# A change to a kernel

A Trainium2 kernel in raw Bass. Each change is traced through the code before it is run; then its result is given, and at the end why.

## The inputs

From the reference program:

~~~python
kernel_name = 'mk_seq_preln_d1_jaxref_r8_f3d498'
_drawn_inputs = setup_inputs
def setup_inputs(seed: int=0):
    np.random.seed(seed)
    _w = jnp.asarray
    def _L0_attn_setup():
        import jax, jax.numpy as jnp
        import numpy as np
        DIM_IN, DIM_K, DIM_V, N_QUERY = (128, 128, 128, 8)
        def _kaiming_uniform(key, shape):
            fan_in = shape[-2] if len(shape) > 1 else shape[-1]
            gain = 1.0 / np.sqrt(3.0)
            bound = gain * np.sqrt(3.0 / fan_in)
            return jax.random.uniform(key, shape, jnp.float32, -bound, bound)
        key = jax.random.key(seed)
        kx, kq, kk, kv, ko = jax.random.split(key, 5)
        x = jax.random.normal(kx, (4, 256, DIM_IN), dtype=jnp.float32)
        proj_q = _kaiming_uniform(kq, (N_QUERY, DIM_IN, DIM_K))
        proj_k = _kaiming_uniform(kk, (DIM_IN, DIM_K))
        proj_v = _kaiming_uniform(kv, (DIM_IN, DIM_V))
        proj_o = _kaiming_uniform(ko, (N_QUERY, DIM_IN, DIM_V))
        return {'x': x, 'proj_q': proj_q, 'proj_k': proj_k, 'proj_v': proj_v, 'proj_o': proj_o}
    _L0_attn_in = _L0_attn_setup()
    def _L0_ffn_setup():
        import jax, jax.numpy as jnp
        import numpy as np
        EMBED = 128
        D_FF = 4 * EMBED
        N_EXPERTS = 8
        TOP_K = 2
        B, S = (2, 128)
        key = jax.random.key(seed)
        ks = jax.random.split(key, 10)
        sc_d = 1.0 / np.sqrt(EMBED)
        sc_h = 1.0 / np.sqrt(D_FF)
        return {'inputs': jax.random.normal(ks[0], (B, S, EMBED), jnp.float32), 'rw1': jax.random.normal(ks[1], (EMBED, D_FF), jnp.float32) * sc_d, 'rb1': jnp.zeros((D_FF,), jnp.float32), 'rw2': jax.random.normal(ks[2], (D_FF, N_EXPERTS), jnp.float32) * sc_h, 'rb2': jnp.zeros((N_EXPERTS,), jnp.float32), 'W1': jax.random.normal(ks[3], (N_EXPERTS, EMBED, D_FF), jnp.float32) * sc_d, 'b1': jnp.zeros((N_EXPERTS, D_FF), jnp.float32), 'W2': jax.random.normal(ks[4], (N_EXPERTS, D_FF, EMBED), jnp.float32) * sc_h, 'b2': jnp.zeros((N_EXPERTS, EMBED), jnp.float32)}
    _L0_ffn_in = _L0_ffn_setup()
    _d = {'L0_attn_x': _L0_attn_in['x'], 'L0_attn_proj_q': _L0_attn_in['proj_q'], 'L0_attn_proj_k': _L0_attn_in['proj_k'], 'L0_attn_proj_v': _L0_attn_in['proj_v'], 'L0_attn_proj_o': _L0_attn_in['proj_o'], 'L0_ffn_rw1': _L0_ffn_in['rw1'], 'L0_ffn_rb1': _L0_ffn_in['rb1'], 'L0_ffn_rw2': _L0_ffn_in['rw2'], 'L0_ffn_rb2': _L0_ffn_in['rb2'], 'L0_ffn_W1': _L0_ffn_in['W1'], 'L0_ffn_b1': _L0_ffn_in['b1'], 'L0_ffn_W2': _L0_ffn_in['W2'], 'L0_ffn_b2': _L0_ffn_in['b2']}
    _x0 = _d['L0_attn_x']
    _d['L0_attn_x'] = jax.random.normal(jax.random.fold_in(jax.random.key(seed), 1), (2, 2048, 128), dtype=_x0.dtype)
    del _x0
    return _d
def setup_inputs(seed=0):
    import zlib
    import numpy as np
    out = dict(_drawn_inputs(seed))
    spreads = {'L0_ffn_rb1': (0.0, 0.1),
     'L0_ffn_rb2': (0.0, 0.1),
     'L0_ffn_b1': (0.0, 0.1),
     'L0_ffn_b2': (0.0, 0.1)}
    factors = {}
    for name, (base, spread) in spreads.items():
        noise = np.random.default_rng([zlib.crc32(name.encode()), seed]).standard_normal(out[name].shape)
        drawn = base * np.exp(spread * noise) if base else spread * noise
        out[name] = jnp.asarray(drawn.astype(out[name].dtype))
    for name, factor in factors.items():
        out[name] = (out[name] * factor).astype(out[name].dtype)
    return out
~~~

## The kernel

This version passes the check below. Parts that the changes do not touch are left out, as marked.

~~~python
import numpy as np
B, N, D = 2, 2048, 128
HEADS = 8
P = 128
EPS = 1e-5
FF = 512
EXPERTS = 8
CH = 512
TPC = CH // P
TPB = N // P
CPB = N // CH
GPB = CPB * HEADS
TILES = B * TPB
CHUNKS = B * CPB
FT = FF // P
HI, LO = 0, 1
GR = 64
def attention(nc, t):
# ... lines 19 to 23 left out
    ds = bass.ds
    x_sb, ident = t["x_sb"], t["ident"]
    SP = 96
    YW = D + 2
    AHEAD = 3
    PV_LAG = 3
    AT_COPY, AT_O, AT_Y, AT_G, AT_MAX = 4, 3, 6, 10, 14
    PREP = 5
# ... lines 32 to 37 stand in the diff
            return ctx.enter_context(nc.sbuf_tensor(name, shape, dt))
        def pb(name, shape):
            return ctx.enter_context(nc.psum_tensor(name, shape, f32))
# ... lines 41 to 46 stand in the diff
        a_hl = sb("a_hl", [P, HEADS, 2, D], f32r)
        a_cur = sb("a_cur", [P, 2, 2, D], f32r)
        m_hl = sb("m_hl", [P, 2, HEADS, YW], f32r)
        bn = sb("bn", [P, TPB, 6])
        mv = sb("mv", [P, TPB, 2])
        mhalf = sb("mhalf", [P, TPB])
        rstd = sb("rstd", [P, TPB])
        xn = sb("xn", [P, TPB, D])
        val_hl = sb("val_hl", [P, B, 2, TPB, D], f32r)
        key_hl = sb("key_hl", [P, B, 2, N], f32r)
        spare = val_hl[:, B - 1, :, :, :].rearrange("p a (i h) d -> p (a i) h d", h=HEADS)
        lhs_hl, woT_hl = spare[:, 0:2, :, :], spare[:, 2:4, :, :]
        new_hi = sb("new_hi", [P, 2, CH], f32r)
        new_lo = sb("new_lo", [P, CH], f32r)
        q_hl = sb("q_hl", [P, 2, 2, CH], f32r)
# ... lines 62 to 69 stand in the diff
        st = pb("st", [P, 2, CH])
        mp = pb("mp", [P, 2, CH])
        ob = pb("ob", [P, 2, CH])
        wb = pb("wb", [P, 2, CH])
        s_x, s_w = sem("x_loaded"), sem("w_loaded")
        s_b2c, s_ffn = sem("b2_cleared"), sem("ffn_loaded")
        s_id0, s_id = sem("ident_cleared"), sem("ident_ready")
        s_mh, s_pad, s_pick = sem("mhalf_ready"), sem("pad_cleared"), sem("m_pick_ready")
# ... lines 78 to 84 stand in the diff
        s_xt, s_xhi, s_xlo = sem("xn_transposed"), sem("xT_hi"), sem("xT_lo")
        s_ac = sem("a_copied")
        s_q, s_nhi, s_nlo = sem("queries_done"), sem("new_hi_ready"), sem("new_lo_ready")
        s_chi, s_clo = sem("q_hi_copied"), sem("q_lo_copied")
        s_mp, s_mx, s_nm = sem("max_scores"), sem("tile_max"), sem("row_max")
        s_mt, s_row = sem("max_transposed"), sem("shift_in_q")
        s_st, s_hi, s_lo = sem("scores_done"), sem("exp_hi"), sem("exp_lo")
# ... lines 92 to 98 stand in the diff
            for b in range(B):
                if b > 0:
                    sp.wait_ge(s_x, 16 * b)
                sp.dma_start(x_sb[:, b * TPB:(b + 1) * TPB, :],
                             t["x"][b, :, :].rearrange("(n p) d -> p n d", p=P)).then_inc(s_x, 16)
            sp.dma_start(t["rw1_raw"][:, :], t["rw1"]).then_inc(s_ffn, 16)
            sp.dma_start(t["rw2_sb"][:, :, :], t["rw2"].rearrange("(f p) e -> p f e", p=P)).then_inc(s_ffn, 16)
            sp.dma_start(t["bias_raw"][0:EXPERTS * FT, :],
# ... lines 107 to 118 left out
        def _(pool):
            pool.memset(ident[:, :], 0.0).then_inc(s_id0, 1)
# ... lines 121 to 123 left out
            pool.affine_select(out=ident[:, :], in_=ident[:, :], compare_op=ALU.not_equal, fill=1.0,
                               base=0, pattern=[[-1, P]], channel_multiplier=1).then_inc(s_id, 1)
            pool.memset(pad[:, :, :], 0.0).then_inc(s_pad, 1)
            pool.memset(m_hl[:, :, :, D:YW].bitcast(f32), 0.0).then_inc(s_pick, 1)
            pool.wait_ge(s_mh, 1)
            def copy_a(head, parity):
                pool.tensor_copy(a_cur[:, parity, :, :].rearrange("p a n -> p (a n)"),
                                 a_hl[:, ds(head, 1), :, :].bitcast(f32)
                                 .rearrange("p h a n -> p (h a n)")).then_inc(s_ac, 1)
            def phase(G, head, parity):
                pool.wait_ge(s_q, G + 1)
                pool.sem_inc(s_pass, 1)
                copy_a(head, parity)
            def power(b):
# ... lines 138 to 147 stand in the diff
                        power(b + 1)
                    if b + 1 == B:
                        stop = min(stop, GPB - 2)
                    with pool.Fori(0, (stop - start) // 2) as i:
                        phase(b * GPB + start + i * 2, (i * 2 + start + 2) & (HEADS - 1), 0)
                        phase(b * GPB + start + i * 2 + 1, (i * 2 + start + 3) & (HEADS - 1), 1)
            pool.wait_ge(s_q, B * GPB)
        @block.scalar
        def _(act):
# ... lines 157 to 180 stand in the diff
                act.activation(new_hi[:, k % 2, :], wb[:, 0, :], ACT.Copy).then_inc(s_nhi, 1)
            def copy_q_hi(G, k):
                act.wait_ge(s_nhi, G + 1)
                act.activation(q_hl[:, k % 2, HI, :], new_hi[:, k % 2, :].bitcast(f32),
                               ACT.Copy).then_inc(s_chi, 1)
            def shift_row(G, k):
                act.wait_ge(s_mt, G + 1)
                act.activation(q_hl[SP:SP + 1, k % 2, HI, :], wb[SP:SP + 1, 1, :],
                               ACT.Copy).then_inc(s_row, 1)
            def exps(G, tile, fresh=False):
# ... lines 191 to 193 left out
                act.activation(pf[:, tile % 4, :], st[:, tile % 2, :], ACT.Exp)
                act.activation(pt_hl[:, tile % 4, HI, :], st[:, tile % 2, :], ACT.Exp).then_inc(s_hi, 1)
            def o_hi(G, p):
                act.wait_ge(s_pv, (G + 1) * TPB)
                act.activation(oT_hl[:, HI, :], ob[:, p, :], ACT.Copy).then_inc(s_ohi, 1)
            def phase(G, p, first=False, following=True, queries=True, prep=0, togo=0):
                q = 1 - p
                for s in range(TPB):
                    exps(G, s, fresh=first and s < 4)
                    if s == AT_O and not first:
                        o_hi(G - 1, q)
                    if s == AT_COPY and following:
                        copy_q_hi(G + 1, q)
                    if s == AT_G and queries:
# ... lines 208 to 221 stand in the diff
            shift_row(0, 0)
            for b in range(B):
                phase(b * GPB, 0, first=b == 0)
                with act.Fori(0, (GPB - 1 - PREP) // 2) as i:
                    phase(b * GPB + i * 2 + 1, 1)
                    phase(b * GPB + i * 2 + 2, 0)
                for togo in range(PREP, 0, -1):
                    phase((b + 1) * GPB - togo, togo % 2, following=togo > 1 or b + 1 < B,
                          queries=togo > 2 or b + 1 < B, prep=(b + 1) % B, togo=togo)
            o_hi(B * GPB - 1, 1)
        @block.vector
        def _(dve):
            def low(out, x, hi):
# ... lines 235 to 258 stand in the diff
            def copy_q_lo(G, k):
                dve.wait_ge(s_nlo, G + 1)
                dve.tensor_copy(q_hl[:, k % 2, LO, :], new_lo[:, :].bitcast(f32)).then_inc(s_clo, 1)
            def tile_max(G, k, n):
                dve.wait_ge(s_mp, G * TPB + n + 1)
                dve.tensor_reduce(mx[:, k, n // CPB, n % CPB:n % CPB + 1], mp[:, n % 2, :], AX.X,
                                  ALU.max).then_inc(s_mx, 1)
            def row_max(G, k):
                dve.wait_ge(s_mx, (G + 1) * TPB)
                dve.tensor_reduce(pad[:, :, SP], mx[:, k, :, :], AX.X, ALU.max,
                                  negate=True).then_inc(s_nm, 1)
            def exp_lo(G, tile):
                dve.wait_ge(s_hi, G * TPB + tile + 1)
                low(pt_hl[:, tile % 4, LO, :], pf[:, tile % 4, :], pt_hl[:, tile % 4, HI, :])\
                    .then_inc(s_lo, 1)
            def o_lo(G, p):
                dve.wait_ge(s_ohi, G + 1)
                low(oT_hl[:, LO, :], ob[:, p, :], oT_hl[:, HI, :]).then_inc(s_olo, 1)
            def y_add(G, tile0):
                dve.wait_ge(s_y, G + 1)
                units = wb[:, :, 0:2 * YW].rearrange("p c (u w) -> p c u w", w=YW)
                dve.reciprocal(rcp[:, :].rearrange("p (c u) -> p c u", u=2),
                               units[:, :, :, D]).then_inc(s_rcp, 1)
                dve.wait_ge(s_rcp, G + 1)
                for u in range(TPC):
                    tok = x_sb[:, ds(tile0 + u, 1), :].rearrange("p a d -> p (a d)")
                    last = dve.scalar_tensor_tensor(tok, units[:, u // 2, u % 2, 0:D],
                                                    rcp[:, u:u + 1], tok, ALU.mult, ALU.add)
                last.then_inc(s_yadd, 1)
            def stats(b, n):
                last = dve.bn_stats(bn[:, n, :], x_sb[:, b * TPB + n, :])
                if n == TPB - 1:
                    last.then_inc(s_bn, 1)
            def mean_var(b, half):
                dve.wait_ge(s_bn, b + 1)
                for n in range(half * TPB // 2, (half + 1) * TPB // 2):
                    last = dve.bn_aggr(mv[:, n, :], bn[:, n, :])
                if half == 1:
                    last.then_inc(s_mv, 1)
# ... lines 298 to 300 left out
            def normalise(b, n):
                dve.wait_ge(s_rstd, b + 1)
                last = dve.tensor_scalar(xn[:, n, :], x_sb[:, b * TPB + n, :],
                                         mv[:, n, 0:1], rstd[:, n:n + 1], ALU.subtract, ALU.mult)
                if n % TPC == TPC - 1:
                    last.then_inc(s_xn, 1)
            def set_one(b, c):
                dve.wait_ge(s_xn, b * CPB + c + 1)
                dve.memset(xn[:, c * TPC:(c + 1) * TPC, SP:SP + 1], 1.0).then_inc(s_one, 1)
            def val_lo(b, c):
                dve.wait_ge(s_vhi, b * CPB + c + 1)
                low(val_hl[:, b, LO, c * TPC:(c + 1) * TPC, :], xn[:, c * TPC:(c + 1) * TPC, :],
# ... lines 313 to 319 stand in the diff
                    stats(b, s)
                if togo == 4 and s < 2:
                    mean_var(b, s)
                if togo == 4 and s == 2:
                    add_eps(b)
                n = (4 - togo) * TPB + s - AT_NORM
                if 0 <= n < TPB:
                    normalise(b, n)
                if n > 0 and n % TPC == 0 and n <= TPB:
                    set_one(b, n // TPC - 1)
                for c in range(CPB):
                    if (togo, s) == AT_VLO[c]:
                        val_lo(b, c)
                    if (togo, s - 2) == AT_XT[c]:
                        key_lo(b, c)
            def phase(G, p, tile0, first=False, following=True, queries=True, prep=0, togo=0):
                q = 1 - p
                for s in range(TPB):
# ... lines 338 to 344 left out
                    elif not first:
                        exp_lo(G - 1, TPB - 1)
                    if n == TPB - 1 and following:
                        row_max(G + 1, q)
                    if s == AT_O and not first:
                        o_lo(G - 1, q)
                    if s == AT_COPY and following:
                        copy_q_lo(G + 1, q)
                    if s == AT_Y and not first:
# ... lines 354 to 359 stand in the diff
            for n in range(TPB):
                stats(0, n)
# ... lines 362 to 383 stand in the diff
                last_chunk = TPB - TPC
                phase(b * GPB, 0, T0 - TPC, first=b == 0)
                with dve.Fori(0, (GPB - 1 - PREP) // 2) as i:
                    phase(b * GPB + i * 2 + 1, 1, T0 + (i & last_chunk))
                    phase(b * GPB + i * 2 + 2, 0, T0 + (i & last_chunk))
                for togo in range(PREP, 0, -1):
                    phase((b + 1) * GPB - togo, togo % 2, T0 + last_chunk,
                          following=togo > 1 or b + 1 < B, queries=togo > 2 or b + 1 < B,
                          prep=(b + 1) % B, togo=togo)
            exp_lo(B * GPB - 1, TPB - 1)
            o_lo(B * GPB - 1, 1)
            y_add(B * GPB - 1, B * TPB - TPC)
        @block.tensor
        def _(pe):
            def product(out, lhs, rhs, start, stop):
# ... lines 399 to 427 stand in the diff
                pe.wait_ge(s_ac, G + 1)
                product(wb[:, 0, :], lambda a: a_cur[:, k % 2, a, :],
                        lambda a: key_hl[:, b, a, ds(col, CH)], True, True).then_inc(s_q, 1)
            def max_scores(b, G, k, n, fresh=False):
                if n == 0:
                    pe.wait_ge(s_nhi, G + 1)
                if not (fresh and n < 2):
                    pe.wait_ge(s_mx, G * TPB + n - 1)
                unit, c = n // CPB, n % CPB
                pe.matmul(mp[:, n % 2, :], new_hi[:, k % 2, unit * P:(unit + 1) * P],
                          key_hl[:, b, HI, c * CH:(c + 1) * CH], start=True, stop=True).then_inc(s_mp, 1)
            def max_transposes(G):
                pe.wait_ge(s_nm, G + 1)
                for u in range(TPC):
                    last = pe.transpose(wb[:, 1, u * P:(u + 1) * P], pad[:, u, :], ident[:, :])
                last.then_inc(s_mt, 1)
            def scores(b, G, p, tile, fresh=False):
# ... lines 445 to 449 left out
                product(st[:, tile % 2, :], lambda a: key_hl[:, b, a, tile * P:(tile + 1) * P],
                        lambda a: q_hl[:, p, a, :], True, True).then_inc(s_st, 1)
            def pv(b, G, p, tile):
                pe.wait_ge(s_lo, G * TPB + tile + 1)
                product(ob[:, p, :], lambda a: val_hl[:, b, a, tile, :],
                        lambda a: pt_hl[:, tile % 4, a, :],
                        tile == 0, tile == TPB - 1).then_inc(s_pv, 1)
            def project(G, head):
                pe.wait_ge(s_olo, G + 1)
                for u in range(TPC):
                    last = product(wb[:, u // 2, u % 2 * YW:(u % 2 + 1) * YW],
                                   lambda a: oT_hl[:, a, u * P:(u + 1) * P],
                                   lambda a: m_hl[:, a, ds(head, 1), :].rearrange("p h w -> p (h w)"),
                                   True, True)
                last.then_inc(s_y, 1)
            def phase(batches, G, p, head, col, first=False, following=True, queries_=True,
# ... lines 466 to 468 left out
                for s in range(TPB):
                    scores(b, G, p, s, fresh=first and s < 2)
                    n = s + AHEAD
                    if n < TPB and following:
                        max_scores(after, G + 1, q, n)
                    elif n >= TPB and queries_:
                        max_scores(after2, G + 2, p, n - TPB)
# ... lines 476 to 481 stand in the diff
                    for c in range(CPB):
                        if prep and (togo, s) == AT_XT[c]:
                            if s > AT_G:
                                pe.wait_ge(s_nlo, G + 3)
# ... lines 486 to 491 stand in the diff
                        if prep and togo in (2, 3):
# ... lines 493 to 509 stand in the diff
            queries(0, 1, 1, 0)
            for n in range(TPB):
# ... lines 512 to 519 stand in the diff
                with pe.Fori(0, (GPB - 1 - PREP) // 2) as i:
                    phase(here, b * GPB + i * 2 + 1, 1, (i * 2) & (HEADS - 1),
                          ((i + 1) & (TPB - TPC)) * P)
                    phase(here, b * GPB + i * 2 + 2, 0, (i * 2 + 1) & (HEADS - 1),
                          ((i + 2) & (TPB - TPC)) * P)
                following = (b + 1) % B
                for togo in range(PREP, 0, -1):
                    phase((b, b, following if togo == 1 else b, following if togo <= 2 else b),
                          (b + 1) * GPB - togo, togo % 2, (-togo - 1) % HEADS,
                          0 if togo <= 2 else N - CH, following=togo > 1 or b + 1 < B,
                          queries_=togo > 2 or b + 1 < B, prep=following, togo=togo)
            for tile in range(TPB - PV_LAG, TPB):
                pv(B - 1, B * GPB - 1, 1, tile)
            project(B * GPB - 1, HEADS - 1)
def experts(nc, t):
# ... lines 535 to 540 left out
    x_sb, ident = t["x_sb"], t["ident"]
# ... lines 542 to 548 left out
    with ExitStack() as ctx:
        def sb(name, shape, dt=f32):
            return ctx.enter_context(nc.sbuf_tensor(name, shape, dt))
        def pb(name, shape):
            return ctx.enter_context(nc.psum_tensor(name, shape, f32))
        def sem(name):
            return ctx.enter_context(nc.semaphore(name))
# ... lines 556 to 558 left out
        b2_hl = sb("b2_hl", [GR, 2, D], f32r)
# ... lines 560 to 568 left out
        xn = sb("xn2", [P, CH])
        xT_hl = sb("xT_hl", [P, 2, 2, CH], f32r)
        rh = sb("rh", [P, FT, CH])
        sT = sb("sT", [EXPERTS, CH])
# ... lines 573 to 585 left out
        gT = sb("gT", [GR, 2, CH], f32r)
        gbc = sb("gbc", [P, 2, CH])
        tt = sb("tt", [P, 4, CH])
        h_hl = sb("h_hl", [P, RING, 2, CH], f32r)
        y_sb = sb("y_sb", [P, CH])
        zb = pb("zb", [P, 4, CH])
        yb = pb("yb", [P, CH])
        gb = pb("gb", [P, CH])
        mb = pb("mb", [P, 2, CH])
        s_pad, s_se0, s_se1, s_sel = sem("gpad_cleared"), sem("sel_cleared"), sem("sel_half"), sem("sel_ready")
        s_iu, s_io, s_mh = sem("iota_made"), sem("iota_ready"), sem("mhalf_ready2")
        s_pass = sem("passed2")
        s_bt, s_bias = sem("bias_transposed"), sem("bias_ready")
        s_rwhi, s_rwlo = sem("rw1_hi"), sem("rw1_lo")
        s_b2hi, s_b2lo = sem("b2_hi"), sem("b2_lo")
        s_w1hi, s_w1lo, s_w2hi, s_w2lo = sem("w1_hi"), sem("w1_lo"), sem("w2_hi"), sem("w2_lo")
        s_bn, s_mv, s_ve, s_rstd, s_xn = (sem(n) for n in (
            "bn_stats2", "mean_var2", "var_eps2", "rstd_ready2", "xn_ready2"))
        s_xt, s_xhi, s_xlo = sem("x_transposed"), sem("xT_hi"), sem("xT_lo")
        s_r, s_rh, s_s, s_sT = sem("router_z"), sem("router_h"), sem("scores_done2"), sem("sT_ready")
        s_st, s_s8, s_top, s_idx, s_idf = (sem(n) for n in (
            "scores_transposed", "scores_ready", "top_ready", "idx_ready", "idxf_ready"))
        s_eq, s_mask, s_sh, s_e8, s_em, s_gs, s_gr, s_g = (sem(n) for n in (
            "equal_ready", "mask_ready", "shifted_ready", "gate_exp", "gate_masked", "gate_sum",
            "gate_rcp", "gates_ready"))
        s_gt, s_ghi, s_glo = sem("gates_transposed"), sem("gT_hi"), sem("gT_lo")
        s_gb, s_gbc = sem("gate_spread"), sem("gbc_ready")
        s_z, s_tt, s_hhi, s_hlo, s_w2 = (sem(n) for n in (
            "z_done", "tt_ready", "h_hi", "h_lo", "second_done"))
        s_y, s_ysb, s_yt, s_yadd = sem("y_chunk"), sem("y_in_sbuf"), sem("y_transposed"), sem("y_added2")
        s_out = sem("out_stored")
        block = ctx.enter_context(nc.Block())
        @block.sync
        def _(sp):
            out = t["out"].rearrange("b n d -> (b n) d")
            with sp.Fori(0, CHUNKS) as c:
                sp.wait_ge(s_yadd, c + 1)
                sp.dma_start(out[ds(c * CH, CH), :].rearrange("(u p) d -> p u d", p=P),
# ... lines 624 to 626 left out
        def _(pool):
# ... lines 628 to 633 left out
            pool.memset(gpad[:, :, :], 0.0).then_inc(s_pad, 1)
# ... lines 635 to 646 left out
            for raw, hl, hi, lo in ((w1_raw, w1_hl, s_w1hi, s_w1lo), (w2_raw, w2_hl, s_w2hi, s_w2lo)):
                for e in range(EXPERTS):
                    pool.wait_ge(hi, e + 1)
                    pool.tensor_tensor(hl[:, LO, e, :], raw[:, e, :], hl[:, HI, e, :].bitcast(f32),
                                       ALU.subtract).then_inc(lo, 1)
# ... lines 652 to 654 left out
        def _(act):
            act.activation(rw1_hl[:, HI, :], rw1_raw[:, :], ACT.Copy).then_inc(s_rwhi, 1)
            act.activation(b2_hl[:, HI, :], b2_raw[:, :], ACT.Copy).then_inc(s_b2hi, 1)
            act.wait_ge(s_bt, 1)
            act.activation(biasT[:, :], gb[:, 0:NB], ACT.Copy).then_inc(s_bias, 1)
            act.wait_ge(s_bias, 1)
            def x_hi(C, q):
                act.wait_ge(s_xt, C + 1)
                act.activation(xT_hl[:, q, HI, :], mb[:, 0, :], ACT.Copy).then_inc(s_xhi, 1)
# ... lines 664 to 667 left out
            def score(C):
                act.wait_ge(s_s, C + 1)
                act.activation(sT[:, :], mb[0:EXPERTS, 0, :], ACT.Copy).then_inc(s_sT, 1)
# ... lines 671 to 673 left out
            def gate_hi(C, q):
                act.wait_ge(s_gt, C + 1)
                act.activation(gT[:, q, :], mb[0:GR, 1, :], ACT.Copy).then_inc(s_ghi, 1)
            def gate_copy(C, e):
                act.wait_ge(s_gb, C * EXPERTS + e + 1)
                act.activation(gbc[:, e % 2, :], gb[:, :], ACT.Copy).then_inc(s_gbc, 1)
            x_hi(0, 0)
            for e in range(EXPERTS):
                act.activation(w1_hl[:, HI, e, :], w1_raw[:, e, :], ACT.Copy).then_inc(s_w1hi, 1)
# ... lines 683 to 685 left out
            for e in range(EXPERTS):
                act.activation(w2_hl[:, HI, e, :], w2_raw[:, e, :], ACT.Copy).then_inc(s_w2hi, 1)
# ... lines 688 to 690 left out
            def phase(C, p, prep=True, first=False):
                q = 1 - p
                for k in range(SLOTS):
                    act.wait_ge(s_tt, C * SLOTS + k + 1)
                    if not (first and k < RING):
# ... lines 696 to 699 left out
                    if k == 2 and not first:
                        act.wait_ge(s_y, C)
                        act.activation(y_sb[:, :], yb[:, :], ACT.Copy).then_inc(s_ysb, 1)
# ... lines 703 to 716 left out
            phase(0, 0, first=True)
# ... lines 718 to 722 left out
            act.activation(y_sb[:, :], yb[:, :], ACT.Copy).then_inc(s_ysb, 1)
        @block.vector
        def _(dve):
            def low(out, x, hi, done):
                dve.tensor_tensor(out, x, hi.bitcast(f32), ALU.subtract).then_inc(done, 1)
            def tile(C, u):
                return x_sb[:, ds(C * TPC + u, 1), :].rearrange("p a d -> p (a d)")
            def moments(C, step):
                if step == 0:
                    for u in range(TPC):
                        last = dve.bn_stats(bn[:, u, :], tile(C, u))
                    last.then_inc(s_bn, 1)
                if step == 1:
                    dve.wait_ge(s_bn, C + 1)
                    dve.sem_inc(s_pass, 1)
                    for u in range(TPC):
                        last = dve.bn_aggr(mv[:, u, :], bn[:, u, :])
                    last.then_inc(s_mv, 1)
# ... lines 741 to 743 left out
            def normalise(C, u):
                if u == 0:
                    dve.wait_ge(s_rstd, C + 1)
                dve.tensor_scalar(xn[:, u * D:(u + 1) * D], tile(C, u), mv[:, u, 0:1],
                                  rstd[:, u:u + 1], ALU.subtract, ALU.mult).then_inc(s_xn, 1)
            def x_lo(C, q):
                dve.wait_ge(s_xhi, C + 1)
                low(xT_hl[:, q, LO, :], mb[:, 0, :], xT_hl[:, q, HI, :], s_xlo)
            def over(a):
                return a.to_broadcast([P, TPC, EXPERTS])
            def gates(C, step):
# ... lines 755 to 760 left out
                if step == 1:
                    dve.wait_ge(s_s8, C + 1)
                    dve.sem_inc(s_pass, 1)
                    for u in range(TPC):
                        last = dve.max(top[:, u, :], s8[:, u, :])
                    last.then_inc(s_top, 1)
                if step == 2:
                    dve.wait_ge(s_top, C + 1)
                    dve.tensor_tensor(shifted[:, :, :], s8[:, :, :], over(top[:, :, 0:1]),
                                      ALU.subtract).then_inc(s_sh, 1)
                    for u in range(TPC):
                        last = dve.max_index(idx[:, u, :], top[:, u, :], s8[:, u, :])
                    last.then_inc(s_idx, 1)
# ... lines 774 to 801 left out
            def gate_lo(C, q):
                dve.wait_ge(s_ghi, C + 1)
                rows = slice(32, 32 + EXPERTS)
                low(gT[rows, q, :], mb[rows, 1, :], gT[rows, q, :], s_glo)
# ... lines 806 to 808 left out
            low(rw1_hl[:, LO, :], rw1_raw[:, :], rw1_hl[:, HI, :], s_rwlo)
            dve.wait_ge(s_b2hi, 1)
            low(b2_hl[:, LO, :], b2_raw[:, :], b2_hl[:, HI, :], s_b2lo)
# ... lines 812 to 814 left out
            dve.wait_ge(s_pad, 1)
# ... lines 816 to 825 left out
            def hidden_lo(C, k):
                dve.wait_ge(s_hhi, C * SLOTS + k + 1)
                dve.scalar_tensor_tensor(h_hl[:, k % RING, LO, :], tt[:, k % 4, :], 0.0,
                                         h_hl[:, k % RING, HI, :].bitcast(f32), ALU.max,
                                         ALU.subtract).then_inc(s_hlo, 1)
# ... lines 831 to 834 left out
            def phase(C, p, prep=True, first=False):
                q = 1 - p
                for k in range(SLOTS):
# ... lines 838 to 843 left out
                    elif not first:
                        hidden_lo(C - 1, SLOTS - 1)
                    if k == LAG + 1 and not first:
# ... lines 847 to 858 left out
            phase(0, 0, first=True)
# ... lines 860 to 866 left out
        def _(pe):
            def product(out, lhs, rhs, start, stop):
                pe.matmul(out, lhs(HI), rhs(HI), start=start, stop=False)
                pe.matmul(out, lhs(HI), rhs(LO), start=False, stop=False)
                return pe.matmul(out, lhs(LO), rhs(HI), start=False, stop=stop)
            pe.transpose(gb[:, 0:NB], bias_raw[:, :], ident[0:NB, 0:NB]).then_inc(s_bt, 1)
            def x_transposes(C):
                pe.wait_ge(s_xn, (C + 1) * TPC)
                for u in range(TPC):
                    last = pe.transpose(mb[:, 0, u * P:(u + 1) * P], xn[:, u * D:(u + 1) * D], ident[:, :])
                last.then_inc(s_xt, 1)
            def router(C, q, f):
                if f == 0:
                    pe.wait_ge(s_xlo, C + 1)
                if f >= 2:
                    pe.wait_ge(s_rh, C * FT + f - 1)
                product(mb[:, f % 2, :], lambda a: rw1_hl[:, a, f * P:(f + 1) * P],
                        lambda a: xT_hl[:, q, a, :], True, True).then_inc(s_r, 1)
            def score(C):
                pe.wait_ge(s_rh, (C + 1) * FT)
                for f in range(FT):
                    last = pe.matmul(mb[0:EXPERTS, 0, :], rw2[:, f, :], rh[:, f, :],
                                     start=f == 0, stop=f == FT - 1)
                last.then_inc(s_s, 1)
            def score_transposes(C):
                pe.wait_ge(s_sT, C + 1)
                pe.sem_inc(s_pass, 1)
                for u in range(TPC):
                    last = pe.transpose(mb[:, 1, u * EXPERTS:(u + 1) * EXPERTS],
                                        sT[:, u * P:(u + 1) * P], ident[0:EXPERTS, 0:EXPERTS])
                last.then_inc(s_st, 1)
            def gate_transposes(C):
                pe.wait_ge(s_g, C + 1)
                for u in range(TPC):
                    last = pe.transpose(mb[:, 1, u * P:(u + 1) * P], gpad[:, u, :], ident[:, :])
                last.then_inc(s_gt, 1)
# ... lines 903 to 908 left out
            def first_product(C, p, k, first):
                if k % FT == 0 and first:
                    pe.wait_ge(s_w1lo, k // FT + 1)
                if not (first and k < 4):
                    pe.wait_ge(s_tt, C * SLOTS + k - 3)
                product(zb[:, k % 4, :], lambda a: w1_hl[:, a, k // FT, k % FT * P:(k % FT + 1) * P],
                        lambda a: xT_hl[:, p, a, :], True, True).then_inc(s_z, 1)
            def second_product(C, k, first):
                if k % FT == 0 and first:
                    pe.wait_ge(s_w2lo, k // FT + 1)
                if k == 0 and not first:
                    pe.wait_ge(s_ysb, C)
                pe.wait_ge(s_hlo, C * SLOTS + k + 1)
                product(yb[:, :], lambda a: w2_hl[:, a, k // FT, k % FT * D:(k % FT + 1) * D],
                        lambda a: h_hl[:, k % RING, a, :], k == 0, False).then_inc(s_w2, 1)
            def finish(C, p):
                pe.matmul(yb[:, :], b2_hl[:, HI, :], gT[:, p, :], start=False, stop=False)
                pe.matmul(yb[:, :], b2_hl[:, LO, :], gT[:, p, :], start=False, stop=True).then_inc(s_y, 1)
            def y_transposes(C):
                pe.wait_ge(s_ysb, C + 1)
                for u in range(TPC):
                    last = pe.transpose(mb[:, 1, u * P:(u + 1) * P], y_sb[:, u * P:(u + 1) * P], ident[:, :])
                last.then_inc(s_yt, 1)
            def phase(C, p, prep=True, first=False):
                q = 1 - p
                for k in range(SLOTS):
                    first_product(C, p, k, first)
                    if k % FT == 1 and k + FT < SLOTS:
                        spread(C, p, k // FT + 1)
                    if k >= LAG:
                        second_product(C, k - LAG, first)
                    elif not first:
# ... lines 941 to 943 left out
                    if k == LAG + 1 and not first:
                        y_transposes(C - 1)
                    if prep:
                        if k == AT_XT:
                            x_transposes(C + 1)
                        for f in range(FT):
                            if k == AT_R[f]:
                                if f == 1 and not first:
# ... lines 952 to 961 left out
            x_transposes(0)
# ... lines 963 to 972 left out
            phase(0, 0, first=True)
# ... lines 974 to 981 left out
def build(nc, t):
# ... lines 983 to 985 left out
    with ExitStack() as ctx:
        t["x_sb"] = ctx.enter_context(nc.sbuf_tensor("x_sb", [P, TILES, D], f32))
        t["ident"] = ctx.enter_context(nc.sbuf_tensor("ident", [P, P], f32))
        for name, shape in (("w1_raw", [P, EXPERTS, FF]), ("w2_raw", [P, EXPERTS, FF]),
                            ("rw1_raw", [P, FF]), ("rw2_sb", [P, FT, EXPERTS]),
                            ("bias_raw", [(EXPERTS + 1) * FT, P]), ("rb2_sb", [P, EXPERTS]),
                            ("b2_raw", [GR, D])):
# ... lines 993 to 995 left out
_INS = {"L0_attn_x": "x", "L0_attn_proj_q": "wq", "L0_attn_proj_k": "wk", "L0_attn_proj_v": "wv",
        "L0_attn_proj_o": "wo", "L0_ffn_rw1": "rw1", "L0_ffn_rb1": "rb1", "L0_ffn_rw2": "rw2",
        "L0_ffn_rb2": "rb2", "L0_ffn_W1": "W1", "L0_ffn_b1": "b1", "L0_ffn_W2": "W2", "L0_ffn_b2": "b2"}
def kernel(**inputs):
# ... lines 1000 to 1008 left out
    t["out"] = nc.dram_tensor("out", (B, N, D), mybir.dt.float32, kind="ExternalOutput").ap()
    build(nc, t)
    return run(nc, [arrays], core_ids=[0]).results[0]["out"]
~~~

## The check

Each version is built for the chip and then run in the instruction-level simulator with its race detector on. The run must end, and the outputs must be finite and agree with the reference within bounds. A version can fail by a data race, a semaphore race, a deadlock, NaN or inf, wrong values, a read of memory that it has not written, or a refusal by the build. The simulator fills memory that was never written with NaN and refuses most reads of bytes that still belong to an earlier tile.

## Change 1, to the kernel above

~~~diff
--- before.py
+++ after.py
@@ -32,6 +32,7 @@
     AT_XT = ((4, 13), (3, 1), (3, 13), (2, 1))
     AT_VHI = ((4, 11), (4, 15), (3, 3), (3, 7))
     AT_VLO = ((3, 8), (2, 8), (1, 2), (1, 8))
+    AT_WO, AT_M, AT_FIRST_VLO = 1, 6, (None, 5, 9, 11)
     AT_NORM = 5
     with ExitStack() as ctx:
         def sb(name, shape, dt=f32):
@@ -41,6 +42,7 @@
         def sem(name):
             return ctx.enter_context(nc.semaphore(name))
         wkv_raw = sb("wkv_raw", [P, 2, D])
+        wo_raw = sb("wo_raw", [P, HEADS, D])
         lhs_f = sb("lhs_f", [P, HEADS, D])
         kv_f = sb("kv_f", [P, 2, D])
         kv_hl = sb("kv_hl", [P, 2, 2, D], f32r)
@@ -62,8 +64,7 @@
         mx = sb("mx", [P, 2, TPC, CPB])
         pad = sb("pad", [P, TPC, P])
         pf = sb("pf", [P, 4, CH])
-        raw = pf[:, :, :].rearrange("p (i c) (h d) -> p i (c h) d", i=2, d=D)
-        wq_raw, wo_raw = raw[:, 0, :, :], raw[:, 1, :, :]
+        wq_raw = pf[:, 0:2, :].rearrange("p c (h d) -> p (c h) d", d=D)
         pt_hl = sb("pt_hl", [P, 4, 2, CH], f32r)
         oT_hl = sb("oT_hl", [P, 2, CH], f32r)
         rcp = sb("rcp", [P, TPC])
@@ -78,7 +79,9 @@
         s_pass = sem("passed")
         s_wt, s_wf = sem("weights_transposed"), sem("weights_reduced")
         s_whi, s_wlo = sem("weights_hi"), sem("weights_lo")
-        s_am, s_amhi, s_amlo = sem("folded"), sem("folded_hi"), sem("folded_lo")
+        s_a, s_ahi, s_alo = sem("a_folded"), sem("a_hi"), sem("a_lo")
+        s_wo, s_wot, s_wohi, s_wolo = sem("wo_loaded"), sem("wo_transposed"), sem("wo_hi"), sem("wo_lo")
+        s_m, s_mhi, s_mlo = sem("m_folded"), sem("m_hi"), sem("m_lo")
         s_bn, s_mv, s_ve = sem("bn_stats"), sem("mean_var"), sem("var_eps")
         s_rstd, s_xn, s_one = sem("rstd_ready"), sem("xn_ready"), sem("xn_one")
         s_vhi, s_vlo = sem("val_hi"), sem("val_lo")
@@ -92,7 +95,11 @@
         s_pv, s_ohi, s_olo = sem("pv_done"), sem("o_hi"), sem("o_lo")
         s_y, s_rcp, s_yadd = sem("y_done"), sem("rcp_ready"), sem("y_added")
         def xt_bank(b, c):
-            return c % 2 if b == 0 else 0
+            if b == 0:
+                return (wb if c < 2 else ob)[:, c % 2, :]
+            return wb[:, 0, :]
+        def by_head(banks):
+            return banks[:, :, :].rearrange("p c (h d) -> p (c h) d", d=D)
         block = ctx.enter_context(nc.Block())
         @block.sync
         def _(sp):
@@ -138,10 +145,8 @@
                 pool.wait_ge(s_ve, b + 1)
                 pool.tensor_tensor(rstd[:, :], mv[:, :, 1], mhalf[:, :], ALU.pow).then_inc(s_rstd, 1)
             power(0)
-            pool.wait_ge(s_amhi, 1)
-            pool.wait_ge(s_amlo, 1)
-            copy_a(0, 0)
-            copy_a(1, 1)
+            pool.wait_ge(s_ahi, 2)
+            pool.wait_ge(s_alo, 1)
             for b in range(B):
                 for part, (start, stop) in enumerate(((0, GPB - PREP + 1), (GPB - PREP + 1, GPB))):
                     if part == 1 and b + 1 < B:
@@ -157,24 +162,22 @@
             act.dma_start(wkv_raw[:, 0, :], t["wk"]).then_inc(s_w, 16)
             act.dma_start(wkv_raw[:, 1, :], t["wv"]).then_inc(s_w, 16)
             act.dma_start(wq_raw[:, :, :], t["wq"].rearrange("h d k -> d h k")).then_inc(s_w, 16)
-            act.dma_start(wo_raw[:, :, :], t["wo"].rearrange("h d v -> d h v")).then_inc(s_w, 16)
+            act.dma_start(wo_raw[:, :, :], t["wo"].rearrange("h d v -> d h v")).then_inc(s_wo, 16)
             act.wait_ge(s_wf, 1)
             act.activation(lhs_hl[:, HI, :, :], lhs_f[:, :, :], ACT.Copy)
-            act.activation(kv_hl[:, HI, :, :], kv_f[:, :, :], ACT.Copy)
-            act.activation(woT_hl[:, HI, :, :], mp[:, :, :].rearrange("p c (h d) -> p (c h) d", d=D),
-                           ACT.Copy).then_inc(s_whi, 1)
-            act.wait_ge(s_am, 1)
-            act.activation(a_hl[:, :, HI, :], st[:, :, :].rearrange("p c (h d) -> p (c h) d", d=D),
-                           ACT.Copy)
-            act.activation(m_hl[:, HI, :, 0:D], ob[:, :, :].rearrange("p c (h d) -> p (c h) d", d=D),
-                           ACT.Copy).then_inc(s_amhi, 1)
+            act.activation(kv_hl[:, HI, :, :], kv_f[:, :, :], ACT.Copy).then_inc(s_whi, 1)
+            def split_a():
+                act.wait_ge(s_a, 1)
+                act.activation(a_cur[:, :, HI, :], by_head(st)[:, 0:2, :], ACT.Copy).then_inc(s_ahi, 1)
+                act.wait_ge(s_ac, 2)
+                act.activation(a_hl[:, :, HI, :], by_head(st), ACT.Copy).then_inc(s_ahi, 1)
             def val_hi(b, c):
                 act.wait_ge(s_one, b * CPB + c + 1)
                 act.activation(val_hl[:, b, HI, c * TPC:(c + 1) * TPC, :],
                                xn[:, c * TPC:(c + 1) * TPC, :], ACT.Copy).then_inc(s_vhi, 1)
             def xt_hi(b, c):
                 act.wait_ge(s_xt, b * CPB + c + 1)
-                act.activation(key_hl[:, b, HI, c * CH:(c + 1) * CH], wb[:, xt_bank(b, c), :],
+                act.activation(key_hl[:, b, HI, c * CH:(c + 1) * CH], xt_bank(b, c),
                                ACT.Copy).then_inc(s_xhi, 1)
             def new_queries_hi(G, k):
                 act.wait_ge(s_q, G + 1)
@@ -208,14 +211,21 @@
                         new_queries_hi(G + 2, p)
                     if s == AT_MAX and following:
                         shift_row(G + 1, q)
+                    if first and s == AT_WO + 1:
+                        act.wait_ge(s_wot, 1)
+                        act.activation(woT_hl[:, HI, :, :], by_head(wb), ACT.Copy).then_inc(s_wohi, 1)
+                    if first and s == AT_M + 1:
+                        act.wait_ge(s_m, 1)
+                        act.activation(m_hl[:, HI, :, 0:D], by_head(wb), ACT.Copy).then_inc(s_mhi, 1)
                     for c in range(CPB):
                         if prep and (togo, s) == AT_VHI[c]:
                             val_hi(prep, c)
                         if prep and (togo, s - 1) == AT_XT[c]:
                             xt_hi(prep, c)
             for c in range(CPB):
+                xt_hi(0, c)
                 val_hi(0, c)
-                xt_hi(0, c)
+            split_a()
             new_queries_hi(0, 0)
             copy_q_hi(0, 0)
             new_queries_hi(1, 1)
@@ -235,24 +245,24 @@
                 return dve.tensor_tensor(out, x, hi.bitcast(f32), ALU.subtract)
             dve.wait_ge(s_pick, 1)
             dve.memset(m_hl[SP:SP + 1, HI, :, D:D + 1].bitcast(f32), 1.0).then_inc(s_pick, 1)
-            dve.wait_ge(s_wt, 1)
-            for h in range(HEADS):
-                src = st[:, h // TPC, h % TPC * D:(h % TPC + 1) * D]
-                dve.tensor_scalar(lhs_f[:, h, :], src, src[:, SP:SP + 1], None, ALU.subtract)
-            for n in range(2):
-                src = wb[:, 0, n * D:(n + 1) * D]
-                last = dve.tensor_scalar(kv_f[:, n, :], src, src[:, SP:SP + 1], None, ALU.subtract)
-            last.then_inc(s_wf, 1)
-            dve.wait_ge(s_whi, 1)
-            low(lhs_hl[:, LO, :, :], lhs_f[:, :, :], lhs_hl[:, HI, :, :])
-            low(kv_hl[:, LO, :, :], kv_f[:, :, :], kv_hl[:, HI, :, :])
-            low(woT_hl[:, LO, :, :], mp[:, :, :].rearrange("p c (h d) -> p (c h) d", d=D),
-                woT_hl[:, HI, :, :]).then_inc(s_wlo, 1)
-            dve.wait_ge(s_amhi, 1)
-            low(a_hl[:, :, LO, :], st[:, :, :].rearrange("p c (h d) -> p (c h) d", d=D), a_hl[:, :, HI, :])
-            low(m_hl[:, LO, :, 0:D], ob[:, :, :].rearrange("p c (h d) -> p (c h) d", d=D),
-                m_hl[:, HI, :, 0:D]).then_inc(s_amlo, 1)
-            dve.wait_ge(s_pad, 1)
+            def reduce_weights():
+                dve.wait_ge(s_wt, 1)
+                for h in range(HEADS):
+                    src = by_head(st)[:, h, :]
+                    dve.tensor_scalar(lhs_f[:, h, :], src, src[:, SP:SP + 1], None, ALU.subtract)
+                for n in range(2):
+                    src = wb[:, 0, n * D:(n + 1) * D]
+                    last = dve.tensor_scalar(kv_f[:, n, :], src, src[:, SP:SP + 1], None, ALU.subtract)
+                last.then_inc(s_wf, 1)
+            def weights_lo():
+                dve.wait_ge(s_whi, 1)
+                low(lhs_hl[:, LO, :, :], lhs_f[:, :, :], lhs_hl[:, HI, :, :])
+                low(kv_hl[:, LO, :, :], kv_f[:, :, :], kv_hl[:, HI, :, :]).then_inc(s_wlo, 1)
+            def a_lo():
+                dve.wait_ge(s_ahi, 1)
+                low(a_cur[:, :, LO, :], by_head(st)[:, 0:2, :], a_cur[:, :, HI, :]).then_inc(s_ac, 2)
+                dve.wait_ge(s_ahi, 2)
+                low(a_hl[:, :, LO, :], by_head(st), a_hl[:, :, HI, :]).then_inc(s_alo, 1)
             def new_queries_lo(G, k):
                 dve.wait_ge(s_nhi, G + 1)
                 low(new_lo[:, :], wb[:, 0, :], new_hi[:, k % 2, :]).then_inc(s_nlo, 1)
@@ -313,7 +323,7 @@
                     val_hl[:, b, HI, c * TPC:(c + 1) * TPC, :]).then_inc(s_vlo, 1)
             def key_lo(b, c):
                 dve.wait_ge(s_xhi, b * CPB + c + 1)
-                low(key_hl[:, b, LO, c * CH:(c + 1) * CH], wb[:, xt_bank(b, c), :],
+                low(key_hl[:, b, LO, c * CH:(c + 1) * CH], xt_bank(b, c),
                     key_hl[:, b, HI, c * CH:(c + 1) * CH]).then_inc(s_xlo, 1)
             def prepare(b, togo, s):
                 if togo == 5:
@@ -354,6 +364,14 @@
                         y_add(G - 1, tile0)
                     if s == AT_G and queries:
                         new_queries_lo(G + 2, p)
+                    if first and s == AT_WO + 2:
+                        dve.wait_ge(s_wohi, 1)
+                        low(woT_hl[:, LO, :, :], by_head(wb), woT_hl[:, HI, :, :]).then_inc(s_wolo, 1)
+                    if first and s == AT_M + 2:
+                        dve.wait_ge(s_mhi, 1)
+                        low(m_hl[:, LO, :, 0:D], by_head(wb), m_hl[:, HI, :, 0:D]).then_inc(s_mlo, 1)
+                    if first and s in AT_FIRST_VLO:
+                        val_lo(0, AT_FIRST_VLO.index(s))
                     if prep:
                         prepare(prep, togo, s)
             dve.wait_ge(s_x, 16)
@@ -362,22 +380,27 @@
             mean_var(0, 0)
             mean_var(0, 1)
             add_eps(0)
+            reduce_weights()
             for c in range(CPB):
                 for n in range(c * TPC, (c + 1) * TPC):
                     normalise(0, n)
                 set_one(0, c)
+                if c == 1:
+                    weights_lo()
             for c in range(CPB):
-                val_lo(0, c)
                 key_lo(0, c)
+            a_lo()
             new_queries_lo(0, 0)
             copy_q_lo(0, 0)
             dve.wait_ge(s_clo, 1)
+            dve.wait_ge(s_pad, 1)
             new_queries_lo(1, 1)
             for n in range(TPB):
                 tile_max(0, 0, n)
             row_max(0, 0)
             for n in range(AHEAD):
                 tile_max(1, 1, n)
+            val_lo(0, 0)
             dve.wait_ge(s_x, 16 * B)
             for b in range(B):
                 T0 = b * TPB
@@ -399,29 +422,36 @@
                 pe.matmul(out, lhs(HI), rhs(HI), start=start, stop=False)
                 pe.matmul(out, lhs(HI), rhs(LO), start=False, stop=False)
                 return pe.matmul(out, lhs(LO), rhs(HI), start=False, stop=stop)
-            pe.wait_ge(s_id, 1)
-            pe.wait_ge(s_w, 64)
-            for h in range(HEADS):
-                cols = slice(h % TPC * D, (h % TPC + 1) * D)
-                pe.transpose(st[:, h // TPC, cols], wq_raw[:, h, :], ident[:, :])
-                pe.transpose(mp[:, h // TPC, cols], wo_raw[:, h, :], ident[:, :])
-            for n in range(2):
-                last = pe.transpose(wb[:, 0, n * D:(n + 1) * D], wkv_raw[:, n, :], ident[:, :])
-            last.then_inc(s_wt, 1)
-            pe.wait_ge(s_wlo, 1)
-            for h in range(HEADS):
-                cols = slice(h % TPC * D, (h % TPC + 1) * D)
-                product(st[:, h // TPC, cols], lambda a: lhs_hl[:, a, h, :], lambda a: kv_hl[:, a, 0, :],
-                        True, True)
-                last = product(ob[:, h // TPC, cols], lambda a: kv_hl[:, a, 1, :],
-                               lambda a: woT_hl[:, a, h, :], True, True)
-            last.then_inc(s_am, 1)
-            pe.wait_ge(s_amlo, 1)
-            pe.wait_ge(s_pick, 2)
+            def weight_transposes():
+                pe.wait_ge(s_id, 1)
+                pe.wait_ge(s_w, 3 * 16)
+                for h in range(HEADS):
+                    pe.transpose(by_head(st)[:, h, :], wq_raw[:, h, :], ident[:, :])
+                for n in range(2):
+                    last = pe.transpose(wb[:, 0, n * D:(n + 1) * D], wkv_raw[:, n, :], ident[:, :])
+                last.then_inc(s_wt, 1)
+            def fold_a():
+                pe.wait_ge(s_wlo, 1)
+                for h in range(HEADS):
+                    last = product(by_head(st)[:, h, :], lambda a: lhs_hl[:, a, h, :],
+                                   lambda a: kv_hl[:, a, 0, :], True, True)
+                last.then_inc(s_a, 1)
+            def wo_transposes():
+                pe.wait_ge(s_wo, 16)
+                pe.wait_ge(s_nlo, 2)
+                for h in range(HEADS):
+                    last = pe.transpose(by_head(wb)[:, h, :], wo_raw[:, h, :], ident[:, :])
+                last.then_inc(s_wot, 1)
+            def fold_m():
+                pe.wait_ge(s_wolo, 1)
+                for c in range(2):
+                    last = product(wb[:, c, :], lambda a: kv_hl[:, a, 1, :],
+                                   lambda a: woT_hl[:, a, c * TPC:(c + 1) * TPC, :], True, True)
+                last.then_inc(s_m, 1)
             def x_transposes(b, c):
                 pe.wait_ge(s_one, b * CPB + c + 1)
                 for u in range(TPC):
-                    last = pe.transpose(wb[:, xt_bank(b, c), u * P:(u + 1) * P], xn[:, c * TPC + u, :],
+                    last = pe.transpose(xt_bank(b, c)[:, u * P:(u + 1) * P], xn[:, c * TPC + u, :],
                                         ident[:, :])
                 last.then_inc(s_xt, 1)
             def queries(b, G, k, col):
@@ -476,6 +506,8 @@
                     if s >= PV_LAG:
                         if b != before and s == PV_LAG:
                             pe.wait_ge(s_vlo, (b + 1) * CPB)
+                        if first and (s - PV_LAG) % TPC == 0:
+                            pe.wait_ge(s_vlo, (s - PV_LAG) // TPC + 1)
                         pv(b, G, p, s - PV_LAG)
                     elif not first:
                         pv(before, G - 1, q, TPB - PV_LAG + s)
@@ -486,6 +518,10 @@
                             else:
                                 pe.wait_ge(s_xlo, prep * CPB + c)
                             x_transposes(prep, c)
+                    if first and s == AT_WO:
+                        wo_transposes()
+                    if first and s == AT_M:
+                        fold_m()
                     if s == AT_Y and not first:
                         if following:
                             pe.wait_ge(s_nlo, G + 2)
@@ -493,17 +529,23 @@
                             pe.wait_ge(s_xlo, prep * CPB + 8 - 2 * togo)
                         project(G - 1, head)
                     if s == AT_G and queries_:
-                        if not first:
+                        if first:
+                            pe.wait_ge(s_mlo, 1)
+                            pe.wait_ge(s_pick, 2)
+                        else:
                             pe.wait_ge(s_yadd, G)
                         queries(after2, G + 2, p, col)
                     if s == AT_MAX and following:
                         if not first and not queries_:
                             pe.wait_ge(s_yadd, G)
                         max_transposes(G + 1)
-            for c in range(CPB):
-                if c >= 2:
-                    pe.wait_ge(s_xlo, c - 1)
-                x_transposes(0, c)
+            weight_transposes()
+            pe.wait_ge(s_wf, 1)
+            x_transposes(0, 0)
+            x_transposes(0, 1)
+            fold_a()
+            x_transposes(0, 2)
+            x_transposes(0, 3)
             pe.wait_ge(s_xlo, CPB)
             queries(0, 0, 0, 0)
             pe.wait_ge(s_nlo, 1)
@@ -512,8 +554,8 @@
                 max_scores(0, 0, 0, n, fresh=True)
             for n in range(AHEAD):
                 max_scores(0, 1, 1, n)
-            pe.wait_ge(s_vlo, CPB)
             max_transposes(0)
+            pe.wait_ge(s_alo, 1)
             for b in range(B):
                 here = (b, b, b, b)
                 phase((max(b - 1, 0), b, b, b), b * GPB, 0, HEADS - 1, 0, first=b == 0)
~~~

### Trace

1. Hunks in order.
- Constants `AT_WO, AT_M, AT_FIRST_VLO`.
- `wo_raw` becomes its own SBUF tensor, and `wq_raw` is `pf[:, 0:2, :]`.
- `s_am*` splits into `s_a/s_ahi/s_alo`, `s_wo*` and `s_m*`.
- `xt_bank` returns banks wb0, wb1, ob0, ob1 for batch 0, and `by_head` views two banks as 8 heads.
- Pool no longer does the first two `copy_a` calls and waits `s_ahi` 2, `s_alo` 1.
- Scalar gets `split_a`, and the wo and m copies move into the first phase.
- Vector gets `reduce_weights`, `weights_lo`, `a_lo`; the `s_pad` wait moves; `val_lo` spreads over the first phase.
- Tensor gets `weight_transposes`, `fold_a`, `wo_transposes`, `fold_m`, with new waits in `phase`.

2. Space. `wo_raw` adds 4096 bytes. The common tensors are 52,896 bytes. Attention totals about 150,416 (`val_hl` and `key_hl` 32,768 each, `pt_hl` 16,384, the rest smaller). The sum is 203,312, against about 208 KiB. It fits with about 9,500 bytes left. PSUM stays at 4 × 2 banks.

3. DMA counts. `s_w` gets two wkv loads and wq, which is 48, and the wait is `3 * 16`. wo signals `s_wo` 16, and `wo_transposes` waits for it. Nothing printed waits for 64 any longer.

4. Could the preamble deadlock?
- PE writes st and wb0, giving `s_wt` 1. Vector reduces, giving `s_wf` 1. Scalar splits HI, giving `s_whi` 1.
- PE passes `s_wf`; `x_transposes(0, 0)` and `(0, 1)` need `s_one` 1 and 2, which vector gives before `weights_lo`.
- Scalar's `xt_hi(0,0)`, `val_hi`, `xt_hi(0,1)`, `val_hi` need only these.
- Vector's `weights_lo` needs `s_whi` 1, already given. `fold_a` follows `s_wlo`.
- Then c=2 and c=3 need `s_one` 3 and 4, which vector reaches without PE.
- Vector's `key_lo` 0..3 needs `s_xhi` 1..4. The chain advances.

5. Banks in the preamble. wb0 held wk/wv; vector's last read is before `s_wf`, and PE waits for it before c=0. c=1 writes wb1, c=2 ob0, c=3 ob1, each for the first time. Each is read by scalar, then by vector after `s_xhi`. `fold_a` writes st only, whose earlier reader ended by `s_wf`. `queries(0)` writes wb0 after `s_xlo` 4. No pair shares a bank unordered.

6. `split_a` and `a_lo` on st. Scalar copies heads 0 and 1 into `a_cur` HI, `s_ahi` 1. Vector writes LO, `.then_inc(s_ac, 2)`. Scalar waits `s_ac` 2 and reads st again, `s_ahi` 2. Vector waits 2 and writes `a_hl` LO, `s_alo` 1. The reads alternate. Can a pool increment meet these waits? Pool passes `s_ahi` 2 and `s_alo` 1 before any `copy_a`, so vector's single +2 is the only source for values 1 and 2. PE's `s_ac` G+1 at G=2 needs 3, from pool's first phase after `s_q` 1. Sequence and parities match the old two copies.

7. Is an increment of 2 legal on a vector instruction? The Trainium skill's overview lists compute semaphores as incrementing by 1. It also states the DMA figure there, and its debugging and PSUM pages name no refusal by a builder for a larger compute increment. This stays a small build risk.

8. Scores overwrite st. PE runs `pe.wait_ge(s_alo, 1)` before the first `phase`, after `max_transposes(0)`. That orders both readers of st. `wq_raw` under `pf[0:2]` was read before `s_wt`, far ahead of the first exps.

9. wb in phase 0.
- PE s=1: waits `s_nlo` 2, so wb0's readers of queries 1 are done. wb1 was last read by `shift_row(0, 0)`. Scores at s=0 read the `q_hl` row that it writes; the waits of `scores` are in left-out lines, but that read has the same need in the passing code.
- Scalar s=2 reads both banks after `s_wot`. Vector s=3 reads after `s_wohi`, giving `s_wolo`.
- PE s=6: `fold_m` waits `s_wolo` and overwrites. Scalar s=7, vector s=8, `s_mlo`.
- PE s=10 waits `s_mlo` 1 and `s_pick` 2, then writes wb0; s=14 writes wb1. All closed.

10. Does that loop block? Vector s=3 needs PE up to s=3. PE s=6 needs `s_lo` for tile 3 (vector s=4) and `s_mx` 8 from tiles of `max_scores` n=9 (vector s=4). Vector s=8 needs PE s=6 and 8. PE s=10 needs vector s=8. No cycle appears.

11. `val_lo`. c=0 precedes the phases. `AT_FIRST_VLO` gives c=1 at s=5, c=2 at 9, c=3 at 11. PE waits `s_vlo` 1, 2, 3, 4 at s=3, 7, 11, 15, each after the matching vector step. xn keeps batch 0 until the `prepare` steps at the end. For b=1 the wait is 8, as before.

12. Aliases. `woT_hl` and `lhs_hl` lie in `val_hl[:, 1]`. Batch 1 values start at togo 4, and scalar has by then waited `s_m` 1, after the last read of woT. kv_hl has its own storage and stays intact for `fold_m`.

13. `fold_m` form. Output `wb[:, c, :]` is [128, 512] in one bank; the moving operand `woT_hl[:, a, 4c:4c+4, :]` is [128, 4, 128], 512 elements in the same head order. The three matmuls start, accumulate and stop on the same bank. In `fold_a`, head h's start clears bits of the bank but not the finished heads' data, as the skill's PSUM page says. The mixed rank of output and moving operand is the second small build risk; element counts agree.

14. `pad`. `s_pad` is now waited before `row_max(0, 0)`, its first vector write. m_hl's pad columns are covered by `s_pick` 2 before the first `project` in phase 1. `s_mlo` covers the rest.

15. Weighing. No ordering or value fault was found. The riskiest new access is wb written by `wo_transposes` and `fold_m` inside phase 0, closed by `pe.wait_ge(s_nlo, 2)`, `s_wolo` and `s_mlo`. The +2 increment and the 3-D moving operand leave some chance of a refusal. The forecast is a pass.

Verdict before the run: it passes the check (chance of passing: 80 in 100).

### Result

The version passed the check.

## Why change 1 passed

A near version failed with a data race:

~~~text
PsumBankConflict: PSUM bank conflict (core 0): DVE READ(st) and the earlier Activation READ(st) both use PSUM bank 0, partitions 0-31, and nothing orders them: the earlier instruction is Activation instruction #16 and engine DVE is only synchronized with Activation instructions through #15.
Prior Instruction I-238 : ACT Activation out=[dt.float32r@a_hl_set:[[2048, 128], [256, 8], [1, 128]]] in=[dt.float32@st_set:[[1024, 128], [1, 1024]], 0, 1, 0] func=ActivationFunctionType.Copy  update:S[a_hi]++1
[cut]
~~~

From that version to this one:

~~~diff
--- before.py
+++ after.py
@@ -170,4 +170,5 @@
                 act.wait_ge(s_a, 1)
                 act.activation(a_cur[:, :, HI, :], by_head(st)[:, 0:2, :], ACT.Copy).then_inc(s_ahi, 1)
+                act.wait_ge(s_ac, 2)
                 act.activation(a_hl[:, :, HI, :], by_head(st), ACT.Copy).then_inc(s_ahi, 1)
             def val_hi(b, c):
~~~

The riskiest place is `st` after `fold_a`. Scalar and vector each read it twice: heads 0 and 1 for `a_cur`, then all heads for `a_hl`. The first vector read waits only `s_ahi` 1, so scalar's second read could run beside it.

The line that prevents this is `act.wait_ge(s_ac, 2)`. Only vector's `.then_inc(s_ac, 2)`, after its first read, can meet it, because pool passes `s_ahi` 2 and `s_alo` 1 before any `copy_a`. Vector's second read waits `s_ahi` 2, and PE waits `s_alo` 1 before scores overwrite `st`.

The near version lacks exactly that wait. Its message names DVE READ(st) and scalar instruction #16, I-238, which writes `a_hl_set` and raises `a_hi`. DVE was synchronized only through #15, likely the `a_cur` copy, so the DVE read is likely the one in `low(a_cur[:, :, LO, :], ...)`.

The deciding rule is that two engines may not access one PSUM bank and quadrant unordered, even when both read. The message shows it, and the Trainium skill's PSUM page states it: a ScalarE read with a VectorE read raised a collision in 20 of 20 executes. This kernel on a chip: not run.

The trace in hindsight. Step 6 decided it: it follows the four reads of `st` through `s_ahi` and `s_ac`, and shows that pool cannot meet the wait early.

Step 10 is false in "`s_mx` 8": `max_scores` with G=1 and n=9 waits 16 + 9 - 1 = 24, which is eight tiles into that group. Its conclusion stands.

Step 9 leaned on left-out lines of `scores` for the order after `shift_row(0, 0)`; step 10 leaned on left-out vector lines for where `exp_lo` and `tile_max` run.

The space sum of step 2 recounts to 203,312 bytes. The result settles, for the build and the simulator, the doubts of steps 7 and 13: the increment of 2 and the 3-D moving operand.

To carry over. When a change makes scalar and vector take turns reading one PSUM bank in several pieces, check a wait in both directions between the pieces, since two unordered reads already collide.
